# A change to a kernel

A Trainium2 kernel in raw Bass. Each change is traced through the code before it is run; then its result is given, and at the end why.

## The inputs

From the reference program:

~~~python
kernel_name = 'mk_flamingo_gated_d4_seqx_r8_dc3a0c'
~~~

The reference program's inputs, by name, type and shape:

~~~text
x: float32 [8, 128, 128]
ctx_1024: float32 [8, 128, 128]
_lenS2: int32 [8]
mask_BxSxS2_bf0: bool [8, 128, 128]
mask_BxSxS2_ik0: int32 [8, 128, 128]
g_xattn: float32 [4]
g_ffn: float32 [4]
L0_xattn_Wq: float32 [16, 64, 128]
L0_xattn_Wk: float32 [16, 64, 128]
L0_xattn_Wv: float32 [16, 64, 128]
L0_xattn_Wo: float32 [128, 1024]
L0_ffn_w_gate: float32 [512, 128]
L0_ffn_w_up: float32 [512, 128]
L0_ffn_w_down: float32 [128, 512]
L1_xattn_w_q: float32 [128, 128]
L1_xattn_w_k: float32 [128, 128]
L1_xattn_w_v: float32 [128, 128]
L1_xattn_w_o: float32 [128, 128]
L1_xattn_b_o: float32 [128]
L1_ffn_Wg: float32 [128, 8]
L1_ffn_W1: float32 [8, 128, 512]
L1_ffn_b1: float32 [8, 512]
L1_ffn_W2: float32 [8, 512, 128]
L1_ffn_b2: float32 [8, 128]
L2_xattn_W: float32 [128, 128]
L2_xattn_b: float32 [128]
L2_ffn_W_fc: float32 [512, 128]
L2_ffn_ln_w: float32 [512]
L2_ffn_ln_b: float32 [512]
L2_ffn_W_proj: float32 [128, 512]
L3_xattn_w_q: float32 [128, 128]
L3_xattn_b_q: float32 [128]
L3_xattn_w_k: float32 [128, 128]
L3_xattn_b_k: float32 [128]
L3_xattn_w_v: float32 [128, 128]
L3_xattn_b_v: float32 [128]
L3_xattn_w_o: float32 [128, 128]
L3_xattn_b_o: float32 [128]
L3_ffn_norm1_w: float32 [128]
L3_ffn_w1: float32 [512, 128]
L3_ffn_act_scale: float32 [1]
L3_ffn_act_bias: float32 [1]
L3_ffn_norm2_w: float32 [512]
L3_ffn_w2: float32 [128, 512]
~~~

## The kernel

This version passes the check below. Parts that the changes do not touch are left out, as marked.

~~~python
from contextlib import ExitStack
import concourse.bass as bass
from concourse import mybir
F32 = mybir.dt.float32
BF16 = mybir.dt.bfloat16
I32 = mybir.dt.int32
U8 = mybir.dt.uint8
U32 = mybir.dt.uint32
ALU = mybir.AluOpType
ACT = mybir.ActivationFunctionType
AX = mybir.AxisListType
P = 128
B = 8
N = B * P
H = 16
DK0 = 64
DK = P // H
GH = 4
G = H // GH
VW = DK + 1
VW0 = DK0 + 1
F = 512
FT = F // P
NE = 8
TOPK = 2
CAP = -(-N * TOPK * 105 // (NE * 100))
SC = 3
SP_ = -(-CAP // SC)
# ... lines 29 to 32 left out
LN_EPS = 1e-5
STATS = 6
SLOTS = 4
PACK_FIRST = dict(ctxT=N, wkT_1=P, wkT_3=P, wvT_13=2 * P, ident=P, ones=P, causal=P, hmask=H, bk_3=1, bq_3=1, gates=8, x=N)
PACK_ATT0 = dict(wkT_0=H * DK0, wqT_0=H * DK0, wvT_0=H * DK0, woT_0=H * DK0)
# ... lines 38 to 44 stand in the diff
TERNARY = ["gateT", "upT", "downT", "fcT", "projT", "w1T", "w2T"]
class Item:
    def __init__(self, b, rep):
        self.b, self.rep, self.k = b, rep, rep % 2
    def back(self, n):
        return Item(self.b - n, self.rep - n) if self.rep - n >= 0 else None
class Event:
    def __init__(self, sem, per, base):
        self.sem, self.per, self.base = sem, per, base
# ... lines 54 to 61 stand in the diff
        for p in list(parts):
            if next(p, parts) is parts:
                parts.remove(p)
            else:
                yield
# ... lines 67 to 73 stand in the diff
            else:
                yield from held
    def slot(layer, s, entries, loop=None):
# ... lines 77 to 82 left out
    def single(layer, s, loop=None):
# ... lines 84 to 95 left out
        elif what[1] in stages:
# ... lines 97 to 102 left out
                    for s in range(first, first + 2):
                        single(layer, s, i)
# ... lines 105 to 116 stand in the diff
            return ctx.enter_context(nc.sbuf_tensor(name, shape, dt))
        def sem(name):
            return ctx.enter_context(nc.semaphore(name))
        shared = {}
        def events(layer, **per):
            out = {}
            for name, n in per.items():
# ... lines 124 to 130 stand in the diff
        for n, pack in enumerate(PACKS):
            tile = sb(f"pack{n}", [P, sum(pack.values())])
            packed.append(tile)
            at = 0
# ... lines 135 to 139 left out
        at = 0
# ... lines 141 to 143 left out
        x_sb = col["x"].rearrange("p (b d) -> p b d", b=B)
        ctxT = col["ctxT"].rearrange("p (b t) -> p b t", b=B)
        ctx_tok = col["ctx"].rearrange("p (b d) -> p b d", b=B)
        ident = col["ident"]
        ones = col["ones"]
        identb = sb("identb", [P, P], BF16)
        onesb = sb("onesb", [P, P], BF16)
        utrib = sb("utrib", [P, P], BF16)
        tanh_g = sb("tanh_g", [P, 8])
# ... lines 153 to 159 left out
        neg2 = sb("neg2", [P, B, P], BF16)
        kT_1 = sb("kT_1", [P, B, P])
        kT_3 = sb("kT_3", [P, B, P])
        va_1 = sb("va_1", [P, B, H, VW])
# ... lines 164 to 171 stand in the diff
        qT = sb("qT", [P, 2, H * DK0])
        kz = sb("kz", [P, 2, 2 * H * DK0])
        va0 = sb("va0", [P, 2, H, VW0])
        prob = sb("prob", [P, 2, F])
        probT = sb("probT", [P, 2, F])
        mx = sb("mx", [P, 2, GH])
        rden = sb("rden", [P, 2, H])
        o_n = sb("o_n", [P, 2, H * DK0])
        oT = sb("oT", [P, 2, H * DK0])
        minus_half = sb("minus_half", [P, 1])[:, 0:1]
# ... lines 182 to 186 left out
        hid = sb("hid", [P, 2, F])
        hid2 = sb("hid2", [P, 2, F])
        sg = sb("sg", [P, 2, F])
        hqT = sb("hqT", [P, 2, F], BF16)
        tern = {n: sb(f"t_{n}", [P, F], F32 if n in ("fcT", "projT") else BF16) for n in TERNARY}
# ... lines 192 to 195 left out
        projw = sb("projw", [P, F])
        crow = sb("crow", [P, P])
# ... lines 198 to 201 left out
        w_tok = sb("w_tok", [P, B, TOPK])
# ... lines 203 to 207 left out
        expert = [expert2[:, n, :] for n in range(2)] + [packed[1][:, EXPERT * n:EXPERT * n + EXPERT] for n in range(EXPERT_BUFS - 2)]
# ... lines 209 to 214 stand in the diff
        bank = [ctx.enter_context(nc.psum_tensor(f"bank{i}", [P, 512], F32)) for i in range(8)]
        S_BANK, T_BANK, O_BANK, R_BANK = (0, 1), (2, 3), (4, 5), (6, 7)
# ... lines 217 to 219 left out
        expert_loaded = [sem(f"expert_loaded{e}") for e in range(NE)]
# ... lines 221 to 224 left out
        y_fetched = [sem(f"y_fetched{b}") for b in range(B)]
# ... lines 226 to 240 left out
        att = dict(ln=3, rs=2, xt=1, xt_sb=1, scores=G, shifted=2 * G, probs=G, probsT=G, probsT_sb=G, pv=G, y=1, resid=1)
        ffn = dict(ln=3, rs=2, xt=1, xt_sb=1, ht=1, ht_sb=1, y=1, resid=1)
        E = {
            A0: events(A0, **att, kps=2, k_sb=4, qps=2, q_sb=2, vps=2, v_sb=2, norm=2 * G, ot=2, ot_sb=2),
            F0: events(F0, **ffn, gate=1, up=1, tanh=1, gate_sb=1, up_sb=1, quant=5, hid=7),
# ... lines 246 to 254 stand in the diff
        emptied = {
# ... lines 256 to 267 stand in the diff
        for a in (A0, A1, A3):
# ... lines 269 to 279 left out
        def wait(eng, layer, name, item, j=None):
# ... lines 281 to 289 stand in the diff
            cut = sum(PACK_FIRST.values()) - N
# ... lines 291 to 330 left out
        def _(pool):
# ... lines 332 to 341 left out
            def masks():
# ... lines 343 to 349 left out
                pool.tensor_scalar(qneg[:, :], lens_f[:, :], col["piota"], NEG, ALU.is_le, ALU.mult).then_inc(pool_const, 1)
                pool.wait_ge(pool_const, 7)
                for b in range(B):
                    pool.tensor_scalar(neg2[:, b, :], col["kiota"], lens_f[:, b:b + 1], qneg[:, b:b + 1], ALU.is_ge,
                                       ALU.mult).then_inc(pool_const, 1)
            def inverse_root(it, layer, name, out, src, scale, eps):
# ... lines 356 to 368 stand in the diff
            def weigh(it):
                wait(pool, F3, "biased", it)
                wait(pool, F3, "ht", it.back(2))
                pool.tensor_tensor(hid2[:, it.k, :], hid[:, it.k, :], col["nw2"], ALU.mult).then_inc(E[F3]["hw"].sem, 1)
            def mask_keys(it, layer, kT, half):
                if it.rep == 0 and half == 0:
                    pool.wait_ge(kv_act, 2 if layer == A1 else 6)
# ... lines 376 to 392 left out
            def fetch(b):
                for j in range(TOPK):
                    pool.indirect_dma_start(y_got[:, b, j, :], None, yrows_d,
                                            bass.IndirectOffsetOnAxis(ap=row_of[:, b, j:j + 1], axis=0)
                                            ).then_inc(y_fetched[b], 16)
# ... lines 398 to 415 stand in the diff
            walk(pool, PLAN, stages, before={(A2, 0): first_fetches}, after={(A0, 1): masks})
        @block.scalar
        def _(act):
            def evac(dst, src, layer, name, **kw):
                act.activation(dst, src, ACT.Identity if kw else ACT.Copy, **kw).then_inc(E[layer][name].sem, 1)
            def xt_sb(it, layer):
                wait(act, layer, "xt", it)
# ... lines 423 to 426 left out
                               scale=float(DK0 if layer == A0 else DK) ** -0.5).then_inc(E[layer]["probs"].sem, 1)
# ... lines 428 to 439 left out
            def q_sb(it, layer):
# ... lines 441 to 443 left out
                else:
                    evac(qT[:, it.k, 0:P], bank[R_BANK[1]][:, 0:P], layer, "q_sb")
# ... lines 446 to 459 stand in the diff
            def hq_sb(it, layer):
                wait(act, layer, "ht", it)
                evac(hqT[:, it.k, :], bank[bank_of_ht[layer]][:, :], layer, "ht_sb", bias=minus_magic)
            def half_gate(it):
                wait(act, F0, "gate", it)
                wait(act, F0, "quant", it)
                wait(act, F0, "hid", it.back(2))
# ... lines 467 to 481 left out
            def hid3(it):
                k = it.k
                wait(act, F3, "hw", it.back(2))
                wait(act, F3, "squared", it)
                act.activation(hid[:, k, :], sg[:, k, :], ACT.Identity, bias=col["act_sb"][:, 1:2],
                               scale=col["act_sb"][:, 0:1]).then_inc(E[F3]["biased"].sem, 1)
                wait(act, F3, "rh", it.back(2))
# ... lines 489 to 500 stand in the diff
                    wait(act, MOE, "h", it, t + 1)
                    act.activation(hT[:, it.k, t, :], bank[t][:, 0:SLOT], ACT.Gelu_apprx_tanh,
                                   bias=expert[it.b % EXPERT_BUFS][:, F + t:F + t + 1]).then_inc(E[MOE]["gelu"].sem, 1)
            def kv_sb(n, c):
                kT, va = ((kT_1, va_1), (kT_3, va_3))[n]
                kw = dict(bias=col["bk_3"]) if n else {}
                half = slice(4 * (c % 2), 4 * (c % 2) + 4)
# ... lines 508 to 531 left out
            stages = {
# ... lines 533 to 536 left out
                F0: [[(1, up_sb)], [], [None, None, (0, xq_sb, F0), (1, hq_sb, F0)], [None, (0, half_gate)]],
# ... lines 538 to 545 stand in the diff
            act.wait_ge(prep_dve, 1)
# ... lines 547 to 550 left out
        def _(pe):
# ... lines 552 to 555 left out
            def claim(it, layer, piece):
                found = before_in_bank(layer, piece, it.rep)
                if found is None:
                    return
                pl, pp, pb = found
                name, j = emptied[pl, pp]
                if pl != layer:
                    wait(pe, pl, name, Item(pb, pb), j)
                    if isinstance(it.b, int):
                        return
                    pl, pp, pb = before_in_bank(layer, piece, it.rep + 2)
                    pb -= 2
                    name, j = emptied[pl, pp]
                    assert pl == layer and E[layer][name].at(Item(pb, pb), j) > 0
                wait(pe, layer, name, Item(it.b + (pb - it.rep), pb), j)
            def bank_of(layer, piece, b):
# ... lines 572 to 574 left out
                if layer in (A0, A1, A3):
# ... lines 576 to 579 left out
                    if piece.startswith("pv"):
                        return O_BANK[int(piece[2]) % 2 if layer == A0 else k]
# ... lines 582 to 588 stand in the diff
                        "y": bank_of_y[layer]}[piece]
            def xt(it, layer):
                wait(pe, layer, "ln" if layer not in (F0, F3) else "quant", it)
                claim(it, layer, "xt")
                src = xn_all[:, it.b, :] if layer == ROUTE else (xm if layer in (F0, F3) else xn[SIDE[layer]])[:, it.k, :]
                pe.transpose(bank[R_BANK[0]][:, 0:P], src, ident).then_inc(E[layer]["xt"].sem, 1)
            def scores(it, layer, g):
# ... lines 596 to 617 left out
                mm_.then_inc(E[layer]["scores"].sem, 1)
# ... lines 619 to 623 left out
                mm_.then_inc(E[layer]["probsT"].sem, 1)
# ... lines 625 to 640 left out
                mm_.then_inc(E[layer]["pv"].sem, 1)
# ... lines 642 to 663 left out
                mm_.then_inc(E[A0]["ot"].sem, 1)
            def y0(it):
# ... lines 666 to 671 left out
                mm_.then_inc(E[A0]["y"].sem, 1)
            def q(it, layer):
                wait(pe, layer, "xt_sb", it)
# ... lines 675 to 677 left out
            def ot(it, layer):
                wait(pe, layer, "norm", it)
# ... lines 680 to 734 stand in the diff
                claim(it, ROUTE, "lg")
                pe.matmul(bank[T_BANK[1]][:, 0:NE], xnT[1][:, it.k, :], col["wg"], start=True, stop=True
                          ).then_inc(E[ROUTE]["logits"].sem, 1)
            def xt_e(it):
                pe.wait_ge(x_loaded[it.b], 16)
                claim(it, MOE, "xt")
                for c in range(SC):
                    mm_ = pe.transpose(bank[R_BANK[0]][:, SP_ * c:SP_ * c + SP_], x_in[0:SP_, it.b, P * c:P * c + P],
                                       ident[0:SP_, 0:SP_])
                mm_.then_inc(E[MOE]["xt"].sem, 1)
# ... lines 745 to 799 left out
                pe.matmul(out, onesb[:, :], before_b[:, it.b, :], start=False, stop=True).then_inc(E[ROUTE]["places"].sem, 1)
# ... lines 801 to 813 left out
            stages = {
# ... lines 815 to 822 left out
                A1: attention(A1),
# ... lines 824 to 831 stand in the diff
            }
            def piece_name(layer, fn, args):
# ... lines 834 to 841 left out
                if fn is up:
# ... lines 843 to 849 stand in the diff
                if fn is not kv3:
# ... lines 851 to 859 left out
        def _(dve):
            def chain(layer, name, it, start=0):
                ev = E[layer][name]
                count = [start]
                def do(ins, hold=True):
                    ins.then_inc(ev.sem, 1)
                    count[0] += 1
                    yield
                    if hold:
                        dve.wait_ge(ev.sem, ev.at(it, count[0]))
# ... lines 870 to 883 stand in the diff
                z = SIDE[layer]
                yield from do(dve.bn_stats(stats[z][:, it.k, :], xs(it)))
                yield from do(dve.bn_aggr(mv[z][:, it.k, :], stats[z][:, it.k, :]), hold=False)
            def ln(it, layer):
                k = it.k
                wait(dve, layer, "rs", it)
                if it.rep >= 2:
                    wait(dve, layer, "xt", it.back(2))
                elif layer in PREVIOUS:
                    last = Item(B - 2 + k, B - 2 + k)
                    wait(dve, PREVIOUS[layer], "xt", last)
                do = chain(layer, "ln", it, 2)
                z = SIDE[layer]
                out = xn_all[:, it.b:it.b + 1, :] if layer == ROUTE else xn[z][:, k:k + 1, :]
# ... lines 898 to 904 stand in the diff
                                         ).then_inc(E[layer]["resid"].sem, 1)
            def resid_q(it, layer):
                wait(dve, layer, "y", it)
                scale = hs[:, it.k, 7:8]
                out = bank[bank_of_y[layer]][:, 0:P].rearrange("p (a n) -> p a n", a=1)
                dve.scalar_tensor_tensor(xs(it), out, scale, xs(it), ALU.mult, ALU.add).then_inc(E[layer]["resid"].sem, 1)
            def shifted(it, layer, g):
                src = bank[S_BANK[g % 2]][:, :].rearrange("p (h t) -> p h t", h=GH)
                m = mx[:, g % 2, :]
                wait(dve, layer, "scores", it, g + 1)
                do = chain(layer, "shifted", it, 2 * g)
# ... lines 916 to 923 stand in the diff
            def v_sb(it, c):
                wait(dve, A0, "vps", it, c + 1)
                wait(dve, A0, "pv", it.back(2), 2 * c + 2)
                dve.tensor_copy(va0[:, it.k, 8 * c:8 * c + 8, 0:DK0], bank[R_BANK[0]][:, :].rearrange(
                    "p (h n) -> p h n", h=8)).then_inc(E[A0]["v_sb"].sem, 1)
            def ot_sb0(it, c):
                wait(dve, A0, "ot", it, c + 1)
                if c == 0:
                    wait(dve, A0, "y", it.back(2))
                dve.tensor_copy(oT[:, it.k, 512 * c:512 * c + 512], bank[R_BANK[1]][:, :]).then_inc(E[A0]["ot_sb"].sem, 1)
# ... lines 934 to 943 left out
            def norm(it, layer):
                src = bank[O_BANK[it.k]][:, 0:H * VW].rearrange("p (h n) -> p h n", h=H)
                wait(dve, layer, "pv", it)
# ... lines 947 to 949 left out
                wait(dve, layer, "ot", it.back(2))
                yield from do(dve.tensor_tensor(o_n[:, it.k, 0:P].rearrange("p (h n) -> p h n", h=H), src[:, :, 0:DK],
# ... lines 952 to 969 stand in the diff
                    dve.wait_ge(wsum_dve, RED_DONE)
                do = chain(F0, "quant", it)
                wait(dve, F0, "up_sb", it.back(2))
# ... lines 973 to 1011 left out
            def hq3(it):
# ... lines 1013 to 1015 left out
                yield from do(dve.tensor_reduce(hs[:, k, 1:2], hid2[:, k, :], AX.X, ALU.max, apply_absolute_value=True))
# ... lines 1017 to 1034 stand in the diff
                do = chain(ROUTE, "lg", it)
                src = bank[T_BANK[1]][:, 0:NE]
# ... lines 1037 to 1044 left out
                                      ).then_inc(E[ROUTE]["before"].sem, 1)
# ... lines 1046 to 1048 left out
                                      ).then_inc(E[ROUTE]["before"].sem, 1)
# ... lines 1050 to 1069 left out
                dve.tensor_copy(xeT[:, it.k, :], bank[R_BANK[0]][:, 0:SLOT]).then_inc(E[MOE]["xt_sb"].sem, 1)
            def y_sb(it):
# ... lines 1072 to 1077 left out
                for rows, n in ((SP_, SC - 1), (CAP - SP_ * (SC - 1), 1)):
                    part = slice(0, P * n) if n > 1 else slice(P * (SC - 1), P * SC)
                    dve.tensor_tensor(y_out[0:rows, it.k, part].rearrange("p (c d) -> p c d", c=n),
# ... lines 1081 to 1095 stand in the diff
                def do(self, ins, hold=True):
                    ins.then_inc(self.s, 1)
                    self.n += 1
                    if hold:
                        dve.wait_ge(self.s, self.n)
# ... lines 1101 to 1152 left out
            stages = {
# ... lines 1154 to 1156 left out
                     [(1, shifted, A0, 3), (0, v_sb, 1), (1, norm0, 0)]],
                F0: [[(2, resid_q, F0), (0, ln_stats, F0)], [[(1, hid0), (0, ln_quant, F0)]], [], []],
# ... lines 1159 to 1166 stand in the diff
            prepare()
            walk(dve, PLAN, stages, before={(A0, 3): means, (MOE, 0): weigh_experts, (A2, 0): fold})
def pack(arrays, pack_):
    import numpy as np
    return np.ascontiguousarray(np.concatenate([arrays[n].reshape(P, w) for n, w in pack_.items()], axis=1))
def kernel(**inputs):
# ... lines 1173 to 1184 left out
        out[0] = v
        return out
# ... lines 1187 to 1193 stand in the diff
        hmask=(part[:, None] // DK == np.arange(H)[None]).astype(f),
# ... lines 1195 to 1200 left out
        b2bc=everywhere(a["L1_ffn_b2"].reshape(-1)), eiota=everywhere(np.arange(NE, dtype=f)), piota=part.astype(f),
# ... lines 1202 to 1204 left out
        woT_2=a["L2_xattn_W"].T,
        bo_1=top_row(a["L1_xattn_b_o"]), bo_2=top_row(a["L2_xattn_b"]), bo_3=top_row(a["L3_xattn_b_o"]),
        gateT=a["L0_ffn_w_gate"].T, upT=a["L0_ffn_w_up"].T, downT=tiles(a["L0_ffn_w_down"].T),
        fcT=a["L2_ffn_W_fc"].T, projT=tiles(a["L2_ffn_W_proj"].T), w1T=a["L3_ffn_w1"].T, w2T=tiles(a["L3_ffn_w2"].T),
# ... lines 1209 to 1220 left out
    args = [nc.dram_tensor(k, v.shape, mybir.dt.from_np(v.dtype), kind="ExternalInput").ap() for k, v in arrays.items()]
# ... lines 1222 to 1228 left out
~~~

## The check

Each version is built for the chip and then run in the instruction-level simulator with its race detector on. The run must end, and the outputs must be finite and agree with the reference within bounds. A version can fail by a data race, a semaphore race, a deadlock, NaN or inf, wrong values, a read of memory that it has not written, or a refusal by the build. The simulator fills memory that was never written with NaN and refuses most reads of bytes that still belong to an earlier tile. The race detector takes semaphore waits and drains, with what follows from them, as order. Queue order serves between TensorE's matmuls and transposes, except in the row-tile case below; on another engine it does not order a compute instruction's write after an earlier compute instruction's read, whatever the distance. It also counts as data races, when nothing orders them, two engines on one PSUM bank and 32-partition quadrant, reads included; two matmuls from different row tiles of one tiling mode into one bank and quadrant; and two Pool instructions in which different Q7 cores both read or both write the same 16 partitions, the cores being counted from each operand's start partition. A wait on an engine's compute instruction covers its earlier compute instructions. Most reads of SBUF or PSUM bytes last written under another tensor's name are refused, padding included.

## Change 1, to the kernel above

~~~diff
--- before.py
+++ after.py
@@ -38,7 +38,7 @@
 PACK_REST = dict(kiota=P, utri=P, eiota=NE, piota=1, act_sb=2, lnw_2=FT, wg=NE, lnb_2=FT,
                  wqT_1=P, woT_1=P, wqT_3=P, woT_3=P, woT_2=P, bo_1=P, bo_2=P, bo_3=P)
 PACK_FFN = dict(gateT=F, upT=F, downT=F, fcT=F, projT=F, w1T=F, w2T=F, nw1=P, nw2=F)
-PACK_CTX = dict(ctx=N, b2bc=NE * P)
+PACK_CTX = dict(ctx=B * (P + 1), b2bc=NE * P)
 PACKS = [PACK_FIRST, PACK_ATT0, PACK_REST, PACK_FFN, PACK_CTX]
 ROWS = dict(bv_3=P)
 EXPERT = F + FT + F
@@ -54,8 +54,8 @@
     def at(self, item, j=None):
         return self.per * item.b + (self.base + (self.per if j is None else j))
 def steps_of(offsets):
-    last = max(at + B + LAG[n] for n, at in offsets.items())
-    return [("steps", [(n, t - at) for n, at in offsets.items() if 0 <= t - at < B + LAG[n]]) for t in range(last)]
+    last = max(at + REPS[n] + LAG[n] for n, at in offsets.items())
+    return [("steps", [(n, t - at) for n, at in offsets.items() if 0 <= t - at < REPS[n] + LAG[n]]) for t in range(last)]
 def turns(*parts):
     parts = list(parts)
     while parts:
@@ -67,7 +67,7 @@
 def walk(eng, plan, stages, before={}, after={}, run=lambda layer, fn, it, *args: fn(it, *args)):
     def stage(layer, s, loop, lag, fn, *args):
         rep = s - lag
-        if 0 <= rep < B:
+        if 0 <= rep < REPS[layer]:
             held = run(layer, fn, Item(rep if loop is None else 2 * loop + rep, rep), *args)
             if held is None:
                 yield
@@ -105,12 +105,14 @@
 RED_DONE = len(TERNARY) + 6
 EXPERT_BUFS = 5
 A0, F0, A1, ROUTE, MOE, A2, F2, A3, F3 = range(9)
-LAG = [3, 2, 3, 1, 2, 3, 2, 3, 2]
-KIND = ["att", "ffn", "att", "route", "moe", "att", "ffn", "att", "ffn"]
+PAIRS = B // 2
+REPS = [B, B, B, B, NE, PAIRS, PAIRS, B, B]
+LAG = [3, 2, 3, 1, 2, 1, 2, 3, 2]
+KIND = ["att", "ffn", "att", "route", "moe", "pair_att", "pair_ffn", "att", "ffn"]
 SIDE = [0, 1, 0, 1, None, 0, 1, 0, 1]
 PLAN = (steps_of({F0: 4, A0: 0, A1: 8, ROUTE: 12})
         + [("steps", [(MOE, s)]) for s in range(NE + 2)]
-        + steps_of({A2: 0, F2: 4, A3: 8, F3: 12}))
+        + steps_of({A2: 0, F2: 1, A3: 3, F3: 7}))
 def build(nc, packs, rows_d, mask0_d, mask1_d, lens_d, experts_d, xrows_d, yrows_d, out_d):
     with ExitStack() as ctx:
         def sb(name, shape, dt=F32):
@@ -124,7 +126,7 @@
                 key = f"{KIND[layer]}_{name}"
                 s, base = shared.get(key) or (sem(key), 0)
                 out[name] = Event(s, n, base)
-                shared[key] = s, base + n * B
+                shared[key] = s, base + n * REPS[layer]
             return out
         col = {}
         packed = []
@@ -164,8 +166,17 @@
         va_3 = sb("va_3", [P, B, H, VW])
         stats = [sb(f"stats{n}", [P, 2, STATS]) for n in range(2)]
         mv = [sb(f"mv{n}", [P, 2, 2]) for n in range(2)]
-        stats_h = sb("stats_h", [P, 2, STATS])
-        mv_h = sb("mv_h", [P, 2, 2])
+        stats_2 = sb("stats_2", [P, 2, 2, STATS])
+        mv_2 = sb("mv_2", [P, 2, 2, 2])
+        rstd_2 = sb("rstd_2", [P, 2, 2])
+        mx_2 = sb("mx_2", [P, 2, 4])
+        rden_2 = sb("rden_2", [P, 2, 2])
+        stats_f = sb("stats_f", [P, 2, 2, STATS])
+        mv_f = sb("mv_f", [P, 2, 2, 2])
+        rstd_f = sb("rstd_f", [P, 2, 2])
+        stats_h = sb("stats_h", [P, 2, 2, STATS])
+        mv_h = sb("mv_h", [P, 2, 2, 2])
+        rstd_h = sb("rstd_h", [P, 2, 2])
         rstd = [sb(f"rstd{n}", [P, 2, 4]) for n in range(2)]
         xn = [sb(f"xn{n}", [P, 2, P]) for n in range(2)]
         xnT = [sb(f"xnT{n}", [P, 2, P]) for n in range(2)]
@@ -209,6 +220,12 @@
         moe_rows = sb("moe_rows", [P, NE * SC * P])
         x_in = moe_rows[:, :].rearrange("p (e n) -> p e n", e=NE)
         y_got = moe_rows[:, 0:B * TOPK * P].rearrange("p (b k d) -> p b k d", b=B, k=TOPK)
+        W2 = 2 * P
+        xn_2, xnT_2, prob_2 = [o_n[:, :, W2 * n:W2 * n + W2] for n in (1, 2, 3)]
+        probT_2, o_2, oT_2 = [oT[:, :, W2 * n:W2 * n + W2] for n in (1, 2, 3)]
+        xn_f, xnT_f = [qT[:, :, W2 * n:W2 * n + W2] for n in (1, 2)]
+        hid_f = [va0[:, :, :, :].rearrange("p k h n -> p (k h n)")[:, 2 * F * k:2 * F * k + 2 * F] for k in range(2)]
+        hT_f = [h[:, :, :].rearrange("p k n -> p (k n)") for h in (hid, hid2)]
         xeT = qT[:, :, 256:256 + SLOT]
         y_out = o_n[:, :, 256:256 + SC * P]
         hT = kz[:, :, :].rearrange("p k (t n) -> p k t n", t=FT)[:, :, :, 0:SLOT]
@@ -246,9 +263,9 @@
             A1: events(A1, **att, q=1, q_sb=1, kz=2, norm=2, ot=1, ot_sb=1),
             ROUTE: events(ROUTE, ln=3, rs=2, xt=1, xt_sb=1, logits=1, lg=4, before=1, places=1, row=2),
             MOE: events(MOE, xt=1, xt_sb=1, h=FT, gelu=FT, y=1, y_sb=2),
-            A2: events(A2, sum=2, ln=3, rs=2, xt=1, xt_sb=1, scores=1, shift=2, probs=1, probsT=1, probsT_sb=1, pv=1,
+            A2: events(A2, sum=4, ln=6, rs=2, xt=1, xt_sb=1, scores=1, shift=2, probs=2, probsT=1, probsT_sb=1, pv=1,
                        norm=2, ot=1, ot_sb=1, y=1, resid=1),
-            F2: events(F2, **ffn, up=1, gelu=1, hid=3, rs_hid=2),
+            F2: events(F2, ln=6, rs=2, xt=1, xt_sb=1, up=2, gelu=2, hid=6, rs_hid=2, ht=2, ht_sb=2, y=1, resid=1),
             A3: events(A3, **att, q=1, q_sb=1, kz=2, norm=2, ot=1, ot_sb=1),
             F3: events(F3, **ffn, quant=8, rq=2, up=1, relu=1, squared=1, biased=1, sumsq=1, hw=1, rh=2, hq=7),
         }
@@ -256,12 +273,13 @@
             (A0, "xt"): ("xt_sb", 1), (A0, "k0"): ("k_sb", 2), (A0, "k1"): ("k_sb", 4), (A0, "q0"): ("q_sb", 1),
             (A0, "q1"): ("q_sb", 2), (A0, "v0"): ("v_sb", 1), (A0, "v1"): ("v_sb", 2), (A0, "ot0"): ("ot_sb", 1),
             (A0, "ot1"): ("ot_sb", 2), (A0, "y"): ("resid", 1),
-            (A2, "xt"): ("xt_sb", 1), (A2, "s"): ("probs", 1), (A2, "t"): ("probsT_sb", 1), (A2, "pv"): ("norm", 2),
+            (A2, "xt"): ("xt_sb", 1), (A2, "s"): ("probs", 2), (A2, "t"): ("probsT_sb", 1), (A2, "pv"): ("norm", 2),
             (A2, "ot"): ("ot_sb", 1), (A2, "y"): ("resid", 1),
             (F0, "xt"): ("xt_sb", 1), (F0, "gate"): ("gate_sb", 1), (F0, "up"): ("up_sb", 1), (F0, "ht"): ("ht_sb", 1),
             (F0, "y"): ("resid", 1),
             (F3, "xt"): ("xt_sb", 1), (F3, "up"): ("relu", 1), (F3, "ht"): ("ht_sb", 1), (F3, "y"): ("resid", 1),
-            (F2, "xt"): ("xt_sb", 1), (F2, "up"): ("gelu", 1), (F2, "ht"): ("ht_sb", 1), (F2, "y"): ("resid", 1),
+            (F2, "xt"): ("xt_sb", 1), (F2, "up0"): ("gelu", 1), (F2, "up1"): ("gelu", 2), (F2, "ht0"): ("ht_sb", 1),
+            (F2, "ht1"): ("ht_sb", 2), (F2, "y"): ("resid", 1),
             (ROUTE, "xt"): ("xt_sb", 1), (ROUTE, "lg"): ("lg", 2), (ROUTE, "places"): ("row", 1),
             (MOE, "xt"): ("xt_sb", 1), (MOE, "y"): ("y_sb", 2),
         }
@@ -281,9 +299,9 @@
             if item is not None:
                 ev = E[layer][name]
                 eng.wait_ge(ev.sem, ev.at(item, j))
-        bank_of_up = {F0: T_BANK[1], F2: T_BANK[1], F3: T_BANK[1]}
-        bank_of_ht = {F0: T_BANK[1], F2: T_BANK[0], F3: T_BANK[0]}
-        bank_of_y = {F0: R_BANK[0], F2: R_BANK[1], F3: R_BANK[1]}
+        bank_of_up = {F0: T_BANK[1], F3: T_BANK[1]}
+        bank_of_ht = {F0: T_BANK[1], F3: T_BANK[0]}
+        bank_of_y = {F0: R_BANK[0], F3: R_BANK[1]}
         block = ctx.enter_context(nc.Block())
         @block.sync
         def _(sp):
@@ -356,13 +374,20 @@
                 ev = E[layer][name]
                 pool.tensor_scalar(out, src, scale, eps, ALU.mult, ALU.add).then_inc(ev.sem, 1)
                 pool.wait_ge(ev.sem, ev.at(it, 1))
-                pool.tensor_tensor(out, out, minus_half, ALU.pow).then_inc(ev.sem, 1)
+                half = minus_half if out.shape[-1] == 1 else minus_half.to_broadcast([P, out.shape[-1]])
+                pool.tensor_tensor(out, out, half, ALU.pow).then_inc(ev.sem, 1)
             def rs(it, layer):
                 wait(pool, layer, "ln", it, 2)
                 inverse_root(it, layer, "rs", rstd[SIDE[layer]][:, it.k, 0:1], mv[SIDE[layer]][:, it.k, 1:2], 1.0, LN_EPS)
+            def rs_2(it):
+                wait(pool, A2, "ln", it, 4)
+                inverse_root(it, A2, "rs", rstd_2[:, it.k, :], mv_2[:, it.k, :, 1], 1.0, LN_EPS)
+            def rs_f(it):
+                wait(pool, F2, "ln", it, 4)
+                inverse_root(it, F2, "rs", rstd_f[:, it.k, :], mv_f[:, it.k, :, 1], 1.0, LN_EPS)
             def rs_hid(it):
-                wait(pool, F2, "hid", it, 2)
-                inverse_root(it, F2, "rs_hid", rstd[1][:, it.k, 1:2], mv_h[:, it.k, 1:2], 1.0, LN_EPS)
+                wait(pool, F2, "hid", it, 4)
+                inverse_root(it, F2, "rs_hid", rstd_h[:, it.k, :], mv_h[:, it.k, :, 1], 1.0, LN_EPS)
             def rms(it, src, j, v, n, name):
                 wait(pool, F3, src, it, j)
                 inverse_root(it, F3, name, v[:, it.k, 4:5], v[:, it.k, 0:1], 1.0 / n, 1e-8)
@@ -398,18 +423,19 @@
             def first_fetches():
                 for k in range(2):
                     pool.wait_ge(y_stored[k], 16 * (NE // 2))
-                fetch(0)
-                fetch(1)
+                for b in range(3):
+                    fetch(b)
             def fetch_ahead(it):
-                if it.rep + 2 < B:
-                    fetch(it.rep + 2)
+                for b in (2 * it.b + 3, 2 * it.b + 4):
+                    if b < B:
+                        fetch(b)
             stages = {
                 A0: [[(0, rs, A0)], [], [], []],
                 F0: [[(0, rs, F0)], [], [], []],
                 A1: [[(0, rs, A1)], [(0, mask_keys, A1, kT_1, 0)], [(0, mask_keys, A1, kT_1, 1)], []],
                 ROUTE: [[(0, rs, ROUTE)], [], [], [(1, scatter)]],
-                A2: [[(0, rs, A2)], [(0, fetch_ahead)], [], []],
-                F2: [[(0, rs, F2)], [], [(1, rs_hid)], []],
+                A2: [[(0, rs_2), (0, fetch_ahead)], [], [], []],
+                F2: [[], [], [(1, rs_hid)], [(0, rs_f)]],
                 A3: [[(0, rs, A3)], [(0, mask_keys, A3, kT_3, 0)], [(0, mask_keys, A3, kT_3, 1)], []],
                 F3: [[(0, rs, F3)], [(0, rms, "quant", 1, qs, P, "rq")], [(1, weigh), (1, rms, "sumsq", 1, hs, F, "rh")], []],
             }
@@ -446,14 +472,30 @@
             def ot_sb(it, layer):
                 wait(act, layer, "ot", it)
                 evac(oT[:, it.k, 0:P], bank[R_BANK[0]][:, 0:P], layer, "ot_sb")
+            def xt_sb2(it):
+                wait(act, A2, "xt", it)
+                evac(xnT_2[:, it.k, :], bank[R_BANK[0]][:, 0:W2], A2, "xt_sb")
             def exps2(it):
                 wait(act, A2, "scores", it)
                 wait(act, A2, "shift", it)
-                act.activation(prob[:, it.k, 0:P], bank[S_BANK[it.k]][:, 0:P], ACT.Exp, bias=mx[:, it.k, 1:2],
-                               scale=float(P) ** -0.5, accum_out=rden[:, it.k, 1:2]).then_inc(E[A2]["probs"].sem, 1)
+                for i in range(2):
+                    act.activation(prob_2[:, it.k, P * i:P * i + P], bank[S_BANK[it.k]][:, P * i:P * i + P], ACT.Exp,
+                                   bias=mx_2[:, it.k, 2 + i:3 + i], scale=float(P) ** -0.5).then_inc(E[A2]["probs"].sem, 1)
             def probsT_sb2(it):
                 wait(act, A2, "probsT", it)
-                evac(probT[:, it.k, 0:P], bank[O_BANK[1 - it.k]][:, 0:P], A2, "probsT_sb")
+                evac(probT_2[:, it.k, :], bank[T_BANK[it.k]][:, 0:W2], A2, "probsT_sb")
+            def ot_sb2(it):
+                wait(act, A2, "ot", it)
+                evac(oT_2[:, it.k, :], bank[R_BANK[0]][:, 0:W2], A2, "ot_sb")
+            def xt_sbf(it):
+                wait(act, F2, "xt", it)
+                evac(xnT_f[:, it.k, :], bank[R_BANK[0]][:, 0:W2], F2, "xt_sb")
+            def gelu_f(it, i):
+                wait(act, F2, "up", it, i + 1)
+                act.activation(hid_f[it.k][:, F * i:F * i + F], bank[T_BANK[i]][:, :], ACT.Gelu).then_inc(E[F2]["gelu"].sem, 1)
+            def hT_sbf(it, i):
+                wait(act, F2, "ht", it, i + 1)
+                evac(hT_f[it.k][:, F * i:F * i + F], bank[S_BANK[i]][:, :], F2, "ht_sb")
             def xq_sb(it, layer):
                 wait(act, layer, "xt", it)
                 evac(xqT[:, it.k, :], bank[R_BANK[0]][:, 0:P], layer, "xt_sb", bias=minus_magic)
@@ -489,12 +531,6 @@
                 wait(act, F3, "biased", it)
                 act.activation(sg[:, k, :], hid[:, k, :], ACT.Square, accum_out=hs[:, k, 0:1]
                                ).then_inc(E[F3]["sumsq"].sem, 1)
-            def gelu2(it):
-                wait(act, F2, "up", it)
-                act.activation(hid[:, it.k, :], bank[bank_of_up[F2]][:, :], ACT.Gelu).then_inc(E[F2]["gelu"].sem, 1)
-            def hT_sb2(it):
-                wait(act, F2, "ht", it)
-                evac(hid2[:, it.k, :], bank[bank_of_ht[F2]][:, :], F2, "ht_sb")
             def gelu_e(it):
                 wait(act, MOE, "y", it.back(2))
                 for t in range(FT):
@@ -538,8 +574,8 @@
                 A1: attention(A1),
                 ROUTE: [[], [], [(0, xt_sb, ROUTE)], []],
                 MOE: [[(1, gelu_e)], [], [], []],
-                A2: [[(1, xt_sb, A2), (2, exps2)], [], [(3, ot_sb, A2), (2, probsT_sb2)], []],
-                F2: [[], [(1, gelu2), (2, hT_sb2)], [], [(0, xt_sb, F2)]],
+                A2: [[], [(1, ot_sb2), (0, xt_sb2)], [None, (0, exps2)], [(0, probsT_sb2)]],
+                F2: [[(2, hT_sbf, 1), (1, xt_sbf)], [(1, gelu_f, 0)], [(1, gelu_f, 1)], [(1, hT_sbf, 0)]],
                 A3: attention(A3),
                 F3: [[(1, relu3)], [(1, hid3), None, (2, hq_sb, F3)], [], [None, None, (0, xq_sb, F3)]],
             }
@@ -582,7 +618,9 @@
                     return R_BANK[{"xt": 0, "k0": 0, "k1": 0, "q0": 1, "q1": 1, "v0": 0, "v1": 0, "ot0": 1, "ot1": 1,
                                    "y": 1, "q": 1, "ot": 0}[piece]]
                 if layer == A2:
-                    return {"xt": 6, "ot": 6, "y": 7, "s": S_BANK[k], "t": O_BANK[1 - k], "pv": O_BANK[k]}[piece]
+                    return {"xt": 6, "ot": 6, "y": 7, "s": S_BANK[k], "t": T_BANK[k], "pv": O_BANK[k]}[piece]
+                if layer == F2:
+                    return {"xt": 6, "up0": T_BANK[0], "up1": T_BANK[1], "ht0": S_BANK[0], "ht1": S_BANK[1], "y": 7}[piece]
                 if layer == ROUTE:
                     return {"xt": R_BANK[0], "lg": T_BANK[1], "places": R_BANK[0]}[piece]
                 return {"xt": R_BANK[0], "gate": T_BANK[0], "up": bank_of_up[layer], "ht": bank_of_ht[layer],
@@ -680,55 +718,104 @@
                 claim(it, layer, "ot")
                 pe.transpose(bank[R_BANK[0]][:, 0:P], o_n[:, it.k, 0:P], ident).then_inc(E[layer]["ot"].sem, 1)
             def y(it, layer):
-                n = {A1: 1, A2: 2, A3: 3}[layer]
+                n = {A1: 1, A3: 3}[layer]
                 claim(it, layer, "y")
                 out = bank[R_BANK[1]][:, 0:P]
                 pe.matmul(out, ones, col[f"bo_{n}"], start=True, stop=False)
                 wait(pe, layer, "ot_sb", it)
                 pe.matmul(out, oT[:, it.k, 0:P], col[f"woT_{n}"], start=False, stop=True).then_inc(E[layer]["y"].sem, 1)
+            def xt_pair(it, layer, xn2):
+                wait(pe, layer, "ln", it)
+                claim(it, layer, "xt")
+                for i in range(2):
+                    mm_ = pe.transpose(bank[R_BANK[0]][:, P * i:P * i + P], xn2[:, it.k, P * i:P * i + P], ident)
+                mm_.then_inc(E[layer]["xt"].sem, 1)
+            def xt2(it):
+                xt_pair(it, A2, xn_2)
             def scores2(it):
                 wait(pe, A2, "xt_sb", it)
                 claim(it, A2, "s")
                 if it.rep == 0:
                     pe.wait_ge(pool_const, 7 + B)
-                out = bank[S_BANK[it.k]][:, 0:P].rearrange("p (a n) -> p a n", a=1)
-                pe.matmul(out, identb[:, :], neg2[:, bass.ds(it.b, 1), :], start=True, stop=False)
-                pe.matmul(out, xnT[0][:, it.k, :], ctxT[:, bass.ds(it.b, 1), :], start=False, stop=True
-                          ).then_inc(E[A2]["scores"].sem, 1)
+                for i in range(2):
+                    out = bank[S_BANK[it.k]][:, P * i:P * i + P]
+                    pe.matmul(out, identb[:, :], neg2[:, 2 * it.b + i, :], start=True, stop=False)
+                    mm_ = pe.matmul(out, xnT_2[:, it.k, P * i:P * i + P], ctxT[:, 2 * it.b + i, :], start=False, stop=True)
+                mm_.then_inc(E[A2]["scores"].sem, 1)
             def probsT2(it):
                 wait(pe, A2, "probs", it)
                 claim(it, A2, "t")
-                pe.transpose(bank[O_BANK[1 - it.k]][:, 0:P], prob[:, it.k, 0:P], ident).then_inc(E[A2]["probsT"].sem, 1)
+                for i in range(2):
+                    mm_ = pe.transpose(bank[T_BANK[it.k]][:, P * i:P * i + P], prob_2[:, it.k, P * i:P * i + P], ident)
+                mm_.then_inc(E[A2]["probsT"].sem, 1)
             def pv2(it):
                 wait(pe, A2, "probsT_sb", it)
                 claim(it, A2, "pv")
-                pe.matmul(bank[O_BANK[it.k]][:, 0:P].rearrange("p (a n) -> p a n", a=1), probT[:, it.k, 0:P],
-                          ctx_tok[:, bass.ds(it.b, 1), :], start=True, stop=True).then_inc(E[A2]["pv"].sem, 1)
+                for i in range(2):
+                    mm_ = pe.matmul(bank[O_BANK[it.k]][:, (P + 1) * i:(P + 1) * i + P + 1], probT_2[:, it.k, P * i:P * i + P],
+                                    ctx_tok[:, 2 * it.b + i, :], start=True, stop=True)
+                mm_.then_inc(E[A2]["pv"].sem, 1)
+            def ot2(it):
+                wait(pe, A2, "norm", it)
+                claim(it, A2, "ot")
+                for i in range(2):
+                    mm_ = pe.transpose(bank[R_BANK[0]][:, P * i:P * i + P], o_2[:, it.k, P * i:P * i + P], ident)
+                mm_.then_inc(E[A2]["ot"].sem, 1)
+            def both(tile):
+                return tile.rearrange("p (a n) -> p a n", a=1).to_broadcast([P, 2, P])
+            def y2(it):
+                claim(it, A2, "y")
+                out = bank[R_BANK[1]][:, 0:W2]
+                pe.matmul(out.rearrange("p (a n) -> p a n", a=2), ones, both(col["bo_2"]), start=True, stop=False)
+                wait(pe, A2, "ot_sb", it)
+                for i in range(2):
+                    mm_ = pe.matmul(out[:, P * i:P * i + P], oT_2[:, it.k, P * i:P * i + P], col["woT_2"],
+                                    start=False, stop=(i == 1))
+                mm_.then_inc(E[A2]["y"].sem, 1)
+            def xtf(it):
+                xt_pair(it, F2, xn_f)
+            def upf(it, i):
+                wait(pe, F2, "xt_sb", it)
+                claim(it, F2, f"up{i}")
+                pe.matmul(bank[T_BANK[i]][:, :], xnT_f[:, it.k, P * i:P * i + P], tern["fcT"][:, :], start=True, stop=True
+                          ).then_inc(E[F2]["up"].sem, 1)
+            def htf(it, i):
+                wait(pe, F2, "hid", it, 5 + i)
+                claim(it, F2, f"ht{i}")
+                for t in range(FT):
+                    mm_ = pe.transpose(bank[S_BANK[i]][:, P * t:P * t + P], hid_f[it.k][:, F * i + P * t:F * i + P * t + P], ident)
+                mm_.then_inc(E[F2]["ht"].sem, 1)
+            def yf(it):
+                claim(it, F2, "y")
+                out = bank[R_BANK[1]][:, 0:W2]
+                pe.matmul(out.rearrange("p (a n) -> p a n", a=2), ones, both(crow[:, :]), start=True, stop=False)
+                for i in range(2):
+                    wait(pe, F2, "ht_sb", it, 1 + i)
+                    for t in range(FT):
+                        mm_ = pe.matmul(out[:, P * i:P * i + P], hT_f[it.k][:, F * i + P * t:F * i + P * t + P],
+                                        projw[:, P * t:P * t + P], start=False, stop=(i == 1 and t == FT - 1))
+                mm_.then_inc(E[F2]["y"].sem, 1)
             def up(it, layer, piece, w, lhs):
                 wait(pe, layer, "xt_sb", it)
                 claim(it, layer, piece)
                 pe.matmul(bank[bank_of(layer, piece, it.rep)][:, :], lhs[:, it.k, :], w, start=True, stop=True
                           ).then_inc(E[layer][piece].sem, 1)
             def ht(it, layer):
-                src = hid2 if layer != F2 else hid
                 if layer == F3:
                     wait(pe, layer, "hq", it)
                 else:
                     wait(pe, layer, "hid", it)
                 claim(it, layer, "ht")
                 for t in range(FT):
-                    mm_ = pe.transpose(bank[bank_of_ht[layer]][:, P * t:P * t + P], src[:, it.k, P * t:P * t + P], ident)
+                    mm_ = pe.transpose(bank[bank_of_ht[layer]][:, P * t:P * t + P], hid2[:, it.k, P * t:P * t + P], ident)
                 mm_.then_inc(E[layer]["ht"].sem, 1)
             def y_ffn(it, layer, w):
                 wait(pe, layer, "ht_sb", it)
                 claim(it, layer, "y")
                 out = bank[bank_of(layer, "y", it.rep)][:, 0:P]
-                if layer == F2:
-                    pe.matmul(out, ones, crow[:, :], start=True, stop=False)
-                src = hid2 if layer == F2 else hqT
                 for t in range(FT):
-                    mm_ = pe.matmul(out, src[:, it.k, P * t:P * t + P], w[:, P * t:P * t + P],
-                                    start=(t == 0 and layer != F2), stop=(t == FT - 1))
+                    mm_ = pe.matmul(out, hqT[:, it.k, P * t:P * t + P], w[:, P * t:P * t + P],
+                                    start=(t == 0), stop=(t == FT - 1))
                 mm_.then_inc(E[layer]["y"].sem, 1)
             def logits(it):
                 wait(pe, ROUTE, "xt_sb", it)
@@ -824,8 +911,8 @@
                 ROUTE: [[(1, logits)], [None, None, None, None, (1, places)], [(0, xt, ROUTE)], []],
                 MOE: [[(0, xt_e), (1, hidden, "h0"), (1, hidden, "h1"), (1, hidden, "h2"), (1, hidden, "h3"), (2, down)],
                       [], [], []],
-                A2: [[(1, xt, A2)], [(3, ot, A2), (2, probsT2)], [(1, scores2)], [(2, pv2), (3, y, A2)]],
-                F2: [[(1, up, F2, "up", tern["fcT"][:, :], xnT[1])], [(2, ht, F2)], [None, None, (2, y_ffn, F2, projw)], [(0, xt, F2)]],
+                A2: [[(1, pv2)], [(1, ot2), (0, xt2)], [(1, y2), (0, scores2)], [(0, probsT2)]],
+                F2: [[(2, htf, 1), (2, yf), (1, xtf)], [(1, upf, 0)], [(1, upf, 1)], [(1, htf, 0)]],
                 A3: attention(A3),
                 F3: [[(1, up, F3, "up", tern["w1T"][:, :], xqT)], [None, None, (2, ht, F3)], [None, None, (2, y_ffn, F3, tern["w2T"])],
                      [None, None, (0, xt, F3)]],
@@ -843,7 +930,9 @@
                     return args[1]
                 if fn is hidden:
                     return args[0]
-                return {xt_e: "xt", down: "y", places: "places", y0: "y", q: "q", ot: "ot", y: "y", scores2: "s", probsT2: "t", pv2: "pv", ht: "ht",
+                if fn in (upf, htf):
+                    return {upf: "up", htf: "ht"}[fn] + str(args[0])
+                return {xt2: "xt", ot2: "ot", y2: "y", xtf: "xt", yf: "y", xt_e: "xt", down: "y", places: "places", y0: "y", q: "q", ot: "ot", y: "y", scores2: "s", probsT2: "t", pv2: "pv", ht: "ht",
                         y_ffn: "y", logits: "lg"}[fn]
             order = []
             def note(layer, fn, it, *args):
@@ -870,14 +959,14 @@
                 return do
             def xs(it):
                 return x_sb[:, bass.ds(it.b, 1), :]
-            PREVIOUS = {A1: A0, ROUTE: F0, A2: A1, F2: ROUTE, A3: A2, F3: F2}
-            BEFORE = {F0: A0, A1: F0, ROUTE: A1, A2: ROUTE, F2: A2, A3: F2, F3: A3}
+            PREVIOUS = {A1: A0, ROUTE: F0, A3: A1, F3: ROUTE}
+            BEFORE = {F0: A0, A1: F0, ROUTE: A1, F3: A3}
             def ln_stats(it, layer):
                 if layer == A0:
                     if it.rep == 0:
                         dve.wait_ge(loaded[5], 16)
-                elif layer == A2:
-                    wait(dve, A2, "sum", it)
+                elif layer == A3:
+                    wait(dve, F2, "resid", Item(it.b // 2, it.b // 2))
                 else:
                     wait(dve, BEFORE[layer], "resid", it)
                 do = chain(layer, "ln", it)
@@ -898,7 +987,7 @@
                 yield from do(dve.tensor_scalar(out, xs(it), mv[z][:, k, 0:1], rstd[z][:, k, 0:1], ALU.subtract, ALU.mult),
                    hold=layer in (F0, F3))
             def resid(it, layer):
-                n = {A0: 0, A1: 1, A2: 2, A3: 3, F2: 6}[layer]
+                n = {A0: 0, A1: 1, A3: 3}[layer]
                 wait(dve, layer, "y", it)
                 out = bank[bank_of_y.get(layer, R_BANK[1])][:, 0:P].rearrange("p (a n) -> p a n", a=1)
                 dve.scalar_tensor_tensor(xs(it), out, tanh_g[:, n:n + 1], xs(it), ALU.mult, ALU.add
@@ -916,8 +1005,6 @@
                 yield from do(dve.tensor_reduce(m, src, AX.X, ALU.max))
                 if g >= 2 or it.rep >= 1:
                     wait(dve, layer, "probsT", it, g - 1)
-                elif layer == A3:
-                    wait(dve, A2, "probsT", Item(B - 2 + g, B - 2 + g))
                 yield from do(dve.tensor_tensor(prob[:, g % 2, :].rearrange("p (h t) -> p h t", h=GH), src,
                                      m.rearrange("p (h a) -> p h a", a=1).to_broadcast([P, GH, P]), ALU.subtract),
                    hold=False)
@@ -952,18 +1039,37 @@
                                      r.to_broadcast([P, H, DK]), ALU.mult), hold=False)
             def shift2(it):
                 wait(dve, A2, "scores", it)
-                wait(dve, A2, "probs", it.back(2))
                 do = chain(A2, "shift", it)
-                yield from do(dve.tensor_reduce(mx[:, it.k, 0:1], bank[S_BANK[it.k]][:, 0:P], AX.X, ALU.max))
-                yield from do(dve.tensor_scalar(mx[:, it.k, 1:2], mx[:, it.k, 0:1], -float(P) ** -0.5, None, ALU.mult), hold=False)
+                yield from do(dve.tensor_reduce(mx_2[:, it.k, 0:2], bank[S_BANK[it.k]][:, 0:W2].rearrange("p (i n) -> p i n", i=2),
+                                                AX.X, ALU.max))
+                yield from do(dve.tensor_scalar(mx_2[:, it.k, 2:4], mx_2[:, it.k, 0:2], -float(P) ** -0.5, None, ALU.mult), hold=False)
             def norm2(it):
                 wait(dve, A2, "pv", it)
-                wait(dve, A2, "probs", it)
                 do = chain(A2, "norm", it)
-                yield from do(dve.reciprocal(rden[:, it.k, 0:1], rden[:, it.k, 1:2]))
-                wait(dve, A2, "ot", it.back(2))
-                yield from do(dve.tensor_scalar(o_n[:, it.k, 0:P], bank[O_BANK[it.k]][:, 0:P], rden[:, it.k, 0:1], None, ALU.mult),
-                   hold=False)
+                src = bank[O_BANK[it.k]][:, 0:2 * (P + 1)].rearrange("p (i n) -> p i n", i=2)
+                r = rden_2[:, it.k, :].rearrange("p (i a) -> p i a", a=1)
+                yield from do(dve.reciprocal(r, src[:, :, P:P + 1]))
+                yield from do(dve.tensor_tensor(o_2[:, it.k, :].rearrange("p (i n) -> p i n", i=2), src[:, :, 0:P],
+                                                r.to_broadcast([P, 2, P]), ALU.mult), hold=False)
+            def pair_stats(do, it, st, mean_var):
+                for i in range(2):
+                    yield from do(dve.bn_stats(st[:, it.k, i, :], x_sb[:, 2 * it.b + i, :]))
+                    yield from do(dve.bn_aggr(mean_var[:, it.k, i, :], st[:, it.k, i, :]), hold=False)
+            def pair_ln(it, layer, out, mean_var, r):
+                wait(dve, layer, "rs", it)
+                do = chain(layer, "ln", it, 4)
+                for i in range(2):
+                    yield from do(dve.tensor_scalar(out[:, it.k, P * i:P * i + P], x_sb[:, 2 * it.b + i, :], mean_var[:, it.k, i, 0:1],
+                                                    r[:, it.k, i:i + 1], ALU.subtract, ALU.mult), hold=False)
+            def pair_resid(it, layer):
+                wait(dve, layer, "y", it)
+                x2 = x_sb[:, 2 * it.b:2 * it.b + 2, :]
+                n = {A2: 2, F2: 6}[layer]
+                dve.scalar_tensor_tensor(x2, bank[R_BANK[1]][:, 0:W2].rearrange("p (i n) -> p i n", i=2), tanh_g[:, n:n + 1], x2,
+                                         ALU.mult, ALU.add).then_inc(E[layer]["resid"].sem, 1)
+            def stats_of_f(it):
+                wait(dve, A2, "resid", it)
+                yield from pair_stats(chain(F2, "ln", it), it, stats_f, mv_f)
             def quant0(it):
                 k = it.k
                 if it.rep == 0:
@@ -1017,18 +1123,18 @@
                 wait(dve, F3, "rh", it)
                 yield from rms_quant(do, hs[:, k, :], wmean[:, 6:7], hid2[:, k, :])
                 yield from do(dve.tensor_scalar(hs[:, k, 7:8], hs[:, k, 3:4], tanh_g[:, 7:8], None, ALU.mult))
-            def hid2_stats(it):
-                k = it.k
-                wait(dve, F2, "gelu", it)
-                do = chain(F2, "hid", it)
-                yield from do(dve.bn_stats(stats_h[:, k, :], hid[:, k, :]))
-                yield from do(dve.bn_aggr(mv_h[:, k, :], stats_h[:, k, :]), hold=False)
-            def hid2_ln(it):
-                k = it.k
-                do = chain(F2, "hid", it, 2)
+            def hid_stats(it, i):
+                wait(dve, F2, "gelu", it, i + 1)
+                do = chain(F2, "hid", it, 2 * i)
+                yield from do(dve.bn_stats(stats_h[:, it.k, i, :], hid_f[it.k][:, F * i:F * i + F]))
+                yield from do(dve.bn_aggr(mv_h[:, it.k, i, :], stats_h[:, it.k, i, :]), hold=False)
+            def hid_ln(it):
+                do = chain(F2, "hid", it, 4)
                 wait(dve, F2, "rs_hid", it)
-                yield from do(dve.tensor_scalar(hid[:, k, :], hid[:, k, :], mv_h[:, k, 0:1], rstd[1][:, k, 1:2], ALU.subtract, ALU.mult),
-                   hold=False)
+                for i in range(2):
+                    h = hid_f[it.k][:, F * i:F * i + F]
+                    yield from do(dve.tensor_scalar(h, h, mv_h[:, it.k, i, 0:1], rstd_h[:, it.k, i:i + 1], ALU.subtract, ALU.mult),
+                                  hold=False)
             def choose(it):
                 b = it.b
                 wait(dve, ROUTE, "logits", it)
@@ -1081,15 +1187,16 @@
                                       bank[O_BANK[it.k]][0:rows, part].rearrange("p (c d) -> p c d", c=n),
                                       b2[0:rows].rearrange("p (c d) -> p c d", c=1).to_broadcast([rows, n, P]), ALU.add
                                       ).then_inc(E[MOE]["y_sb"].sem, 1)
-            def moe_sum(it):
-                dve.wait_ge(y_fetched[it.b], 16 * TOPK)
-                do = chain(A2, "sum", it)
-                for j in range(TOPK):
-                    yield from do(dve.scalar_tensor_tensor(x_sb[:, it.b, :], y_got[:, it.b, j, :], w_tok[:, it.b, j:j + 1],
-                                                           x_sb[:, it.b, :], ALU.mult, ALU.add))
             def sum_stats(it):
-                yield from moe_sum(it)
-                yield from ln_stats(it, A2)
+                summed, stats_done = chain(A2, "sum", it), chain(A2, "ln", it)
+                for i in range(2):
+                    b = 2 * it.b + i
+                    dve.wait_ge(y_fetched[b], 16 * TOPK)
+                    for j in range(TOPK):
+                        yield from summed(dve.scalar_tensor_tensor(x_sb[:, b, :], y_got[:, b, j, :], w_tok[:, b, j:j + 1],
+                                                                   x_sb[:, b, :], ALU.mult, ALU.add))
+                    yield from stats_done(dve.bn_stats(stats_2[:, it.k, i, :], x_sb[:, b, :]))
+                    yield from stats_done(dve.bn_aggr(mv_2[:, it.k, i, :], stats_2[:, it.k, i, :]), hold=False)
             class Count:
                 def __init__(self, s):
                     self.s, self.n = s, 0
@@ -1159,8 +1266,9 @@
                 A1: attention(A1),
                 ROUTE: [[(0, ln_stats, ROUTE), (1, choose)], [(0, ln, ROUTE), (1, row_numbers)], [], []],
                 MOE: [[(0, xeT_sb), (2, y_sb)], [], [], []],
-                A2: [[[(3, norm2), (0, sum_stats)]], [(0, ln, A2)], [], [(1, shift2), (3, resid, A2)]],
-                F2: [[(0, ln_stats, F2)], [(0, ln, F2)], [[(1, hid2_stats), (2, resid, F2)]], [(1, hid2_ln)]],
+                A2: [[[(1, norm2), (0, sum_stats)]], [(0, pair_ln, A2, xn_2, mv_2, rstd_2)], [(1, pair_resid, A2), (0, shift2)], []],
+                F2: [[(2, pair_resid, F2), (1, pair_ln, F2, xn_f, mv_f, rstd_f)], [(1, hid_stats, 0)], [(1, hid_stats, 1)],
+                     [(1, hid_ln), (0, stats_of_f)]],
                 A3: attention(A3),
                 F3: [[(0, ln_stats, F3)], [(0, ln_quant, F3)], [(0, scale3), (2, resid_q, F3)], [(1, hq3)]],
             }
@@ -1187,7 +1295,7 @@
     def everywhere(v):
         return np.broadcast_to(v.reshape(1, -1), (P, v.size))
     cols = dict(
-        ctxT=a["ctx_1024"].transpose(2, 0, 1), ctx=a["ctx_1024"].transpose(1, 0, 2), x=a["x"].transpose(1, 0, 2),
+        ctxT=a["ctx_1024"].transpose(2, 0, 1), ctx=np.concatenate([a["ctx_1024"].transpose(1, 0, 2), np.ones((P, B, 1), f)], axis=2), x=a["x"].transpose(1, 0, 2),
         wkT_1=a["L1_xattn_w_k"].T, wkT_3=a["L3_xattn_w_k"].T,
         wvT_13=np.concatenate([a["L1_xattn_w_v"].T, a["L3_xattn_w_v"].T], axis=1),
         ident=np.eye(P, dtype=f), ones=np.ones((P, P), f),
~~~

### Trace

1. Hunks in order.
- PACK_CTX: `ctx` grows from 8·128 to 8·129 columns.
- `steps_of`, `walk`, `REPS`, `LAG`, `KIND`, `PLAN`: A2 and F2 run 4 pairs with their own semaphore kinds. Offsets become A2 0, F2 1, A3 3, F3 7.
- `events`: the base advances by `n * REPS[layer]`.
- New small tiles `*_2`, `*_f`, `*_h`.
- Views over `o_n`, `oT`, `qT`, `va0`, `hid`, `hid2`.
- Event counts and `emptied`: probs=2, hid=6, up=2, ht=2.
- Pool: `rs_2`, `rs_f`, `rs_hid` over two columns, and fetches running three ahead.
- ACT: paired copies, exps without an accumulator output, gelu and hT copies.
- PE: paired matmuls; A2 t moves to the T banks; F2 uses T0/T1, S0/S1, 6 and 7.
- DVE: `PREVIOUS`/`BEFORE` lose A2 and F2, and several waits are removed.
- Host: a ones column is appended to `ctx`.

2. Is the softmax sum right without `accum_out`? `ctx_tok` has d=129, and each matmul writes columns `(P+1)*i` to `(P+1)*i+129`, so 0..128 and 129..257 of one 512-word bank. Column 128 of each half is the sum of exp. `norm2` takes `src[:, :, P:P+1]`. The host array (P,8,129) reshapes to (P,1032), which matches the pack width. The second `start=True` clears bits, not data, as the Trainium skill's PSUM page states, and the first group is already finished. Values are right.

3. `y2`: one bias matmul starts all 256 columns and two matmuls add to disjoint halves without `start`. `yf` does the same with 4 matmuls per half. `scores2` starts half 1 only after half 0 has both its terms. No open group loses its bits.

4. Counts. A2 sum: 2 items × 2 = 4. A2 ln: 4 statistics, then `chain(..., 4)` with 2 more = 6. Pool waits for 4 and PE for 6. F2 hid: 1,2 / 3,4 / 5,6; Pool waits for 4 and PE for `5 + i`. Probs is incremented twice and PE waits for 2. Bases: att now covers A0, A1, A3 at 8 each; the pair kinds start at 0. All match.

5. Fetches. First 0,1,2; `fetch_ahead(0)` 3,4; (1) 5,6; (2) 7, with 8 refused by `b < B`. Pair 1 needs 2,3 and pair 3 needs 6,7. `y_got` has one slot per b, so no slot is reused. `first_fetches` waits for both `y_stored`, so MOE is complete before `moe_rows` is overwritten.

6. Aliases. SLOT=270, so `xeT` is `qT` 256..525, and `y_out` is `o_n` 256..639. `xn_2` (o_n 256..511) is written after `sum_stats` waits on `y_fetched`, which follows `y_stored`; the old store has ended. `xn_f` and `xnT_f` lie over `xeT`, whose PE readers precede the MOE stores. `hid_f` takes 2048 of the 2080 words of `va0`; A0 is long finished. A3 uses only 0:P of `o_n`, `oT`, `qT`. F3 uses `hid` and `hid2` from t=8 on, while F2's last `yf` is at t=3+3=6, and F3 hangs on A3 resid, which hangs on F2 resid and so on F2 y. No overlap is left unordered.

7. Removed wait: `probs` of `it.back(2)` in `shift2`. Could `mx_2[:, k]` be rewritten under exps2(it-2)? DVE waits for scores(it). `scores2(2)` at t=2 claims S0 after s(0), hence probs(0). `scores2(3)` at t=3 finds F2 ht1(0) (t=3, stage 0) last in S1, and waits for ht_sb 2; that ACT copy is queued after exps2(1), and a wait on it covers the earlier ones. Closed by `claim(it, A2, "s")`.

8. Removed wait: `ot` of back(2) before `o_2`. norm2(it) waits for pv(it), queued on PE at t=it+1, after ot2(it-2) at t=it-1. For `xn_2`, DVE has waited for scores(it-2). For `probT_2`, `oT_2`, `prob_2`, ACT waits for a PE event issued after the old reader. `rden_2` is ordered through y(it-2), since ot2 waits for norm.

9. F2 reuse. pair_ln(it) overwrites `xn_f`: DVE has waited for gelu(it-2), which follows up, xt_sb and xt. `hid_f` is overwritten after up(it), F2 step it+1, while htf(it-2,1) is at step it, stage 0. `hT_f` waits for ht(it), behind yf(it-2). The in-place `hid_ln` waits for `rs_hid`, so the bn_stats reads are complete. `rstd_h` is rewritten after hid 4 of the new pair, later in DVE's queue than the old `hid_ln`.

10. Removed A3 waits. `prob` no longer holds A2 data, so the probsT wait loses its purpose; A1's readers are ordered through MOE and F2. `PREVIOUS` A3→A1 names the last ordinary user, since pairs left `xn`; F3→ROUTE names a layer that comes after F0, the last user of `xn[1]`.

11. Deadlock trace at step t.
- Stage 0: PE pv2(t-1) needs ACT's stage-3 copy of the step before; DVE norm2 follows. F2: htf1, ACT hT_sbf 1, yf, DVE pair_resid, pair_ln, xtf, xt_sbf: every queue holds the same order.
- Stage 1: ot2, ot_sb2, then DVE pair_ln, xt2, xt_sb2; upf0, gelu, hid_stats 0.
- Stage 2: y2, pair_resid, scores2, shift2, exps2; upf1, gelu, stats 1, then Pool rs_hid.
- Stage 3: probsT2 and its copy; hid_ln, htf0, its copy; stats_of_f after A2 resid of stage 2; Pool rs_f.
- A3 item 0 at t=3 waits for F2 resid 0, issued by DVE at t=1+2=3, stage 0. F2 precedes A3 in the plan. Items 2, 4, 6 at t=5, 7, 9 need resids of t=4, 5, 6. The stage merging and `attention` are left out, so this first meeting cannot be fully read.

12. Bank conflicts. exps2 reads S after `shift` 2, so DVE and ACT do not meet. In banks 4/5 only norm2 reads A2's output. Every new PE write calls `claim`, and each new piece has an `emptied` entry and a `bank_of` entry; `piece_name` gives up0/up1/ht0/ht1. Bank 6 alternates xt2/ot2/xtf and bank 7 y2/yf, all claimed.

13. Operands. Pool reads only SBUF: `mv_2[:, k, :, 1]`, and minus_half broadcast to 2. DVE's norm and resid each take one PSUM tensor. N=129 and N=512 fit a bank. New semaphores number about 24; new SBUF is about 450 bytes per partition. The full totals cannot be formed.

14. `fold` stays before (A2,0) on DVE; `projw` and `crow` are read by `yf` at t=3, after PE has waited on later DVE events. Its body is left out.

15. Forecast: no fault is found. The riskiest access is A3 item 0's read of `x_sb` and the wait for F2 resid in the same step; DVE's queue issues `(2, pair_resid, F2)` ahead of it by plan order. The riskiest reuse, `mx_2`, is closed by the S claim. The version is expected to pass.

Verdict before the run: it passes the check (chance of passing: 82 in 100).

### Result

The version passed the check. It also gave the right result on a Trainium2 chip.

## Why change 1 passed

A near version deadlocked:

~~~text
DeadlockException: Deadlock detected!
simulate(): machine quiescent with 40 timeline(s) still parked — deadlock:
  core 0 I-105: parked on SemWait { wait: SyncWait { sync_type: semaphore, id: 182, ant_name: Some("ffn_resid"), wait_mode: sem_ge_imm, wait_value: Some(16), wait_reg: None }, receive_overhead_ns: 0 }
  core 0 I-1262: parked on SemWait { wait: SyncWait { sync_type: semaphore, id: 213, ant_name: Some("pair_att_shift"), wait_mode: sem_ge_imm, wait_value: Some(6), wait_reg: None }, receive_overhead_ns: 8 }
[cut]
~~~

From that version to this one:

~~~diff
--- before.py
+++ after.py
@@ -575,6 +575,6 @@
                 ROUTE: [[], [], [(0, xt_sb, ROUTE)], []],
                 MOE: [[(1, gelu_e)], [], [], []],
-                A2: [[], [(1, ot_sb2), (0, xt_sb2)], [(0, exps2)], [(0, probsT_sb2)]],
-                F2: [[(1, xt_sbf), (2, hT_sbf, 1)], [(1, gelu_f, 0)], [(1, gelu_f, 1)], [(1, hT_sbf, 0)]],
+                A2: [[], [(1, ot_sb2), (0, xt_sb2)], [None, (0, exps2)], [(0, probsT_sb2)]],
+                F2: [[(2, hT_sbf, 1), (1, xt_sbf)], [(1, gelu_f, 0)], [(1, gelu_f, 1)], [(1, hT_sbf, 0)]],
                 A3: attention(A3),
                 F3: [[(1, relu3)], [(1, hid3), None, (2, hq_sb, F3)], [], [None, None, (0, xq_sb, F3)]],
@@ -913,5 +913,5 @@
                       [], [], []],
                 A2: [[(1, pv2)], [(1, ot2), (0, xt2)], [(1, y2), (0, scores2)], [(0, probsT2)]],
-                F2: [[(2, htf, 1), (1, xtf), (2, yf)], [(1, upf, 0)], [(1, upf, 1)], [(1, htf, 0)]],
+                F2: [[(2, htf, 1), (2, yf), (1, xtf)], [(1, upf, 0)], [(1, upf, 1)], [(1, htf, 0)]],
                 A3: attention(A3),
                 F3: [[(1, up, F3, "up", tern["w1T"][:, :], xqT)], [None, None, (2, ht, F3)], [None, None, (2, y_ffn, F3, tern["w2T"])],
@@ -1268,6 +1268,6 @@
                 MOE: [[(0, xeT_sb), (2, y_sb)], [], [], []],
                 A2: [[[(1, norm2), (0, sum_stats)]], [(0, pair_ln, A2, xn_2, mv_2, rstd_2)], [(1, pair_resid, A2), (0, shift2)], []],
-                F2: [[(1, pair_ln, F2, xn_f, mv_f, rstd_f), (2, pair_resid, F2)], [(1, hid_stats, 0)], [(1, hid_stats, 1)],
-                     [(0, stats_of_f), (1, hid_ln)]],
+                F2: [[(2, pair_resid, F2), (1, pair_ln, F2, xn_f, mv_f, rstd_f)], [(1, hid_stats, 0)], [(1, hid_stats, 1)],
+                     [(1, hid_ln), (0, stats_of_f)]],
                 A3: attention(A3),
                 F3: [[(0, ln_stats, F3)], [(0, ln_quant, F3)], [(0, scale3), (2, resid_q, F3)], [(1, hq3)]],
~~~

The fragile place is stage 2, where DVE and ACT each serve A2 and F2 from one in-order queue. `turns` runs each part to its next `yield` in rotation, so at plan step 2 DVE's queue runs `pair_resid` of pair 1, the gelu wait and `bn_stats` of `hid_stats` of pair 0 half 1, then the start of `shift2` of pair 2. `hid_stats` waits for `gelu` of `(F2, i=1)`. ACT must therefore issue that gelu before `exps2` of pair 2, which waits for `shift`. The line `A2: [[], [(1, ot_sb2), (0, xt_sb2)], [None, (0, exps2)], [(0, probsT_sb2)]]` does this: `None` gives up A2's first turn, so `(1, gelu_f, 1)` goes first.

The near version has `[(0, exps2)]`. ACT then stands at `exps2` of pair 2, DVE stands at `hid_stats` in front of `shift2`, and the gelu is behind `exps2`: a cycle. The message fits: `pair_att_shift` wants 6, and 2·2+2 = 6 is pair 2. The `ffn_resid` wait for 16 is F3's last item (base 8 plus 8), likely an output store that only follows from the stall. The other swaps are all in F2: that of `hid_ln` and `stats_of_f` first matters in stage 3 of plan step 2, and those in stage 0 on ACT, PE and DVE at plan step 3. The near run stopped before both, so it does not show their effect. The deciding rule, each queue in order with blocking waits, comes from the code.

The trace in hindsight. The forecast was right, but the deciding order was not examined. Step 11 was the step for it: it lists "y2, pair_resid, scores2, shift2, exps2; upf1, gelu, stats 1" as two separate streams and never merges them by `turns`, so neither the `None` before `exps2` nor DVE's `hid_stats` ahead of `shift2` appears. Step 15 chose the A3 read of `x_sb` and `mx_2` as the risks; both closures hold as far as printed. Steps 11 and 14 rest partly on left-out bodies (`attention`, `fold`), and step 13 could not total space; the pass settles these doubts for the build and simulator, and the chip run gave the right values.

To carry over. When two layers' pieces are interleaved on several in-order engine queues, write out the merged queue of each engine for the steps where both layers are active, and check that no wait sits ahead of a piece that the other engine needs before it can meet that wait; a `None` placeholder can be what sets that order.
